# A change to a kernel

A Trainium2 kernel in raw Bass. Each change is traced through the code before it is run; then its result is given, and at the end why.

## The inputs

From the reference program:

~~~python
kernel_name = 'mk_audio_tower_d1_tok_audfeat1024_r4_c34dae'
~~~

The reference program's inputs, by name, type and shape:

~~~text
x: float32 [16, 750, 256]
L0_tok_conv_w: float32 [256, 256, 2]
L0_tok_conv_b: float32 [256]
L0_tok_fusion_ln_w: float32 [256]
L0_tok_fusion_ln_b: float32 [256]
L0_tok_final_ln_w: float32 [256]
L0_tok_final_ln_b: float32 [256]
L0_attn_Wqkv: float32 [256, 768]
L0_attn_bqkv: float32 [768]
L0_attn_Wproj: float32 [256, 256]
L0_attn_bproj: float32 [256]
L0_attn_w1: float32 [1, 32]
L0_attn_b1: float32 [32]
L0_attn_w2: float32 [32, 16]
L0_attn_b2: float32 [16]
L0_attn_c_param: float32 []
L0_attn_L_multiplier: float32 []
L0_ffn_Wq: float32 [16, 256, 16]
L0_ffn_Wk: float32 [16, 256, 16]
L0_ffn_Wv: float32 [16, 256, 16]
L0_ffn_gate_W: float32 [256, 8]
L0_ffn_W1: float32 [8, 256, 1024]
L0_ffn_b1: float32 [8, 1024]
L0_ffn_W2: float32 [8, 1024, 256]
L0_ffn_b2: float32 [8, 256]
L0_ffn_ln1_g: float32 [256]
L0_ffn_ln1_b: float32 [256]
L0_ffn_ln2_g: float32 [256]
L0_ffn_ln2_b: float32 [256]
~~~

## The kernel

This version passes the check below. Parts that the changes do not touch are left out, as marked.

~~~python
import concourse.bass as bass
from concourse import mybir
from concourse.alu_op_type import AluOpType as ALU
from contextlib import ExitStack
F32 = mybir.dt.float32
BF16 = mybir.dt.bfloat16
I32 = mybir.dt.int32
U32 = mybir.dt.uint32
ACT = mybir.ActivationFunctionType
AX_X = mybir.AxisListType.X
B, T_IN, C = 16, 750, 256
T = T_IN // 2
R = 125
NT = T // R
TILES = B * NT
KC = C // 128
H = 16
HD = C // H
W = 32
E = 8
FF = 4 * C
SEG = [R * i * (i + 1) // 2 for i in range(NT + 1)]
# ... lines 23 to 26 left out
Q_PARTS = [0, 0, 0, 1, 1, 2]
K_PARTS = [0, 1, 2, 0, 1, 0]
STACK = len(Q_PARTS) * HD
def count(b, per, c):
    i, off = b
    const = off * per + c
    return const if i is None else i * (2 * per) + const
def wait(eng, sem, value):
    if not isinstance(value, int) or value > 0:
        eng.wait_ge(sem, value)
def wait_alone(eng, *pairs):
    pairs = [(sem, value) for sem, value in pairs if not isinstance(value, int) or value > 0]
    if any(not isinstance(value, int) for _, value in pairs):
        pairs = [(sem, value if isinstance(value, int) else eng.to_reg(value)) for sem, value in pairs]
        eng.wait_ge(pairs[0][0], 1)
    for sem, value in pairs:
        eng.wait_ge(sem, value)
def batches(eng, body, first=2, last=0):
# ... lines 45 to 47 left out
        for par in range(2):
# ... lines 49 to 55 left out
def before(b, n=1):
    return (b[0], b[1] - n)
def rows(b, j=0, n=1):
    at = count(b, NT, j)
    return slice(at, at + n) if isinstance(at, int) else bass.ds(at, n)
def row(b, j):
    at = count(b, NT, j)
    return at
# ... lines 64 to 71 left out
    def sb(self, name, shape, dt=F32):
        return self.ctx.enter_context(self.nc.sbuf_tensor(f"{self.tag}_{name}", shape, dt))
# ... lines 74 to 78 left out
def constants(nc, mem):
    ident = mem.sb("ident", [128, 128])
# ... lines 81 to 93 left out
def tokenize(nc, ident, neghalf, eps, hid, x, conv_w, conv_b, g_fuse, b_fuse, g_fin, b_fin):
    with ExitStack() as ctx:
# ... lines 96 to 100 left out
        xT = m.sb("xT", [128, 2, 2 * KC, R])
# ... lines 102 to 104 left out
        mv = m.sb("mv", [R, 2, NT, 2])
        ve = m.sb("ve", [R, 2, NT])
        rs = m.sb("rs", [R, 2, NT])
# ... lines 108 to 134 left out
        def _(pe):
            pe.wait_ge(consts_in, 96)
            w_ck = w_in[:, :, :].rearrange("p o (c k) -> p o c k", k=2)
            for k in range(2):
                for c in range(KC):
# ... lines 140 to 142 left out
                    for o in range(KC):
                        mm = pe.transpose(p_wt[:, o * 128:(o + 1) * 128],
# ... lines 145 to 147 left out
            def convolve(b, par):
                wait(pe, x_in[par], half_count(b, 16, 16))
                for j in range(NT):
                    q = (par * NT + j) % 2
                    wait(pe, xt_ready, count(b, NT, j - 1))
                    for k in range(2 * KC):
                        mm = pe.transpose(p_xt[q][:, k, 0:R], xin[:, par, j, k * 128:(k + 1) * 128],
# ... lines 155 to 158 left out
                    for k in range(2 * KC):
                        mm = pe.matmul(p_y[q][0:R, 0:C], xT[:, q, k, :], w_sb[:, k, :],
# ... lines 161 to 216 left out
        def _(pool):
            def over_tiles(v):
                return v[:, :].rearrange("p (a c) -> p a c", a=1).to_broadcast([R, NT, C])
            def gains(b, par):
                def rstd(mv, ve, rs, aggr, eps_done, rstd_done):
# ... lines 222 to 232 left out
                hb = hid[:, rows(b, 0, NT), :]
# ... lines 234 to 238 left out
def fire_bias(nc, bias, nd_dram, bias_dram, w1, b1, w2, b2, c_param, l_mult):
    G = 4
    PR = 128 // G
    STEP = 4
    CH = STEP * CAUSAL
    NMM = CH // 500
    with ExitStack() as ctx:
# ... lines 246 to 270 left out
        def _(sp):
# ... lines 272 to 283 left out
            for n in range(N + 1):
                if n < N:
                    if n >= 2:
                        sp.wait_ge(hidden_done, n - 1)
                    for g in range(G):
                        src = nd_dram[g * PR + n * STEP:g * PR + (n + 1) * STEP, :].rearrange("(a r) c -> a (r c)", a=1)
                        sp.dma_start(nd_w[g * W:(g + 1) * W, n % 2, :],
                                     src.to_broadcast([W, CH])).then_inc(nd_in[n % 2], 16)
                if n >= 1:
                    sp.wait_ge(out_done, NMM * n)
                    at = (n - 1) * STEP
# ... lines 295 to 334 left out
        def _(dve):
# ... lines 336 to 338 left out
            dve.tensor_scalar(pos[:, :], pos[:, :], BIAS_EPS, None, ALU.add).then_inc(pos_eps, 1)
# ... lines 340 to 346 left out
            for n in range(N):
                if n >= 2:
                    dve.wait_ge(stored[n % 2], 16 * G * (n // 2))
                for k in range(NMM):
                    u = n * NMM + k
                    dve.wait_ge(mm_done, u + 1)
                    dve.tensor_scalar(outb[:, n % 2, k * 500:(k + 1) * 500], pb[u % 4][:, 0:500], b2c[:, 0:1], None,
                                      ALU.add).then_inc(out_done, 1)
# ... lines 355 to 365 left out
def attention(nc, ident, neghalf, eps, hid, first, wq_in, wk_in, wv_in, scale, bias, tail):
    tag = "a" if first else "f"
    with ExitStack() as ctx:
        m = Memory(nc, ctx, tag)
        XW = NT * R
        wqk = m.sb("wqk", [128, KC, 2 * C])
        wv = m.sb("wv", [128, KC, C])
        wo = m.sb("wo", [128, KC, C]) if first else None
        wg = None if first else m.sb("wg", [128, KC, E])
        qkb = m.sb("qkb", [128, 2 * KC])
        vb = m.sb("vb", [R, C])
        ob = m.sb("ob", [R, C])
        ob2 = None if first else m.sb("ob2", [R, C])
        st = m.sb("st", [R, NT, 6])
# ... lines 380 to 393 stand in the diff
        pr = m.sb("pr", [R, 2, CAUSAL])
        pT = m.sb("pT", [R, 2, CAUSAL])
        oT = m.sb("oT", [128, XW])
        rden = m.sb("rden", [R, NT, 4])
        y = m.sb("y", [R, 2, NT, C])
        yT = xT if first else m.sb("yT", [128, KC, XW])
        p_s = [[m.ps(f"p_s{n}{u}", [128, 512]) for u in range(2)] for n in range(2)]
        p_t = [m.ps(f"p_t{u}", [128, 512]) for u in range(2)]
# ... lines 402 to 408 stand in the diff
        S2 = {} if first else {n: m.sem(n) for n in ("stats_y", "aggr_y", "eps_y", "rstd_y", "normed_y", "gained",
                                                     "shifted", "summed", "resid_added", "wqkv_zero")}
        stacked = [m.sem(f"stacked{n}") for n in range(2)]
        y_out = [m.sem(f"y_out{n}") for n in range(2)]
        h_out = [m.sem(f"h_out{n}") for n in range(2)]
        if not first:
# ... lines 415 to 420 stand in the diff
            for k in range(KC):
                for n, w_ in enumerate((wq_in, wk_in, wv_in)):
                    dst = wv[:, k, :] if n == 2 else w_stage[k][:, n * C:(n + 1) * C]
                    if not first:
                        dst = dst.rearrange("p (h d) -> p h d", d=HD)
                    sp.dma_start(dst, w_(k)).then_inc(S["consts_in"], 16)
            tail["load"](sp, qkb, vb, ob, ob2, wo, wg, S["consts_in"])
            def stacks(b, par):
                for blk in range(2 * KC):
                    n = blk % 2
                    wait_alone(sp, (S["part2"], count(b, 2 * KC, blk + 1)),
                                   (S["scored"], count(b, 2 * H, -2 * H)))
                    to, parts = (qs, Q_PARTS) if blk < KC else (ks, K_PARTS)
# ... lines 434 to 440 stand in the diff
                    wait_alone(sp, (S2["summed"], count(pb, 1, 1)))
                    sp.dma_start(tail["y_rows"][:, rows(pb, 0, NT), :], y[:, 1 - par, :, :]).then_inc(y_out[1 - par], 16)
                if prologue:
                    stacks((b[0], b[1] + 1), 1 - par)
                if epilogue and not first:
                    wait_alone(sp, (S2["resid_added"], count(pb, 1, 1)))
                    sp.dma_start(tail["h_rows"][:, rows(pb, 0, NT), :], hid[:, rows(pb, 0, NT), :]
                                 ).then_inc(h_out[1 - par], 16)
            run_batches(sp, lambda: stacks((None, 0), 0), body)
            if not first:
                sp.wait_ge(S2["summed"], B)
                sp.dma_start(tail["y_rows"][:, (B - 1) * NT:B * NT, :], y[:, 1, :, :]).then_inc(y_out[1], 16)
                sp.wait_ge(S2["resid_added"], B)
                sp.dma_start(tail["h_rows"][:, (B - 1) * NT:B * NT, :],
                             hid[:, (B - 1) * NT:B * NT, :]).then_inc(h_out[1], 16)
                for n in range(2):
                    sp.wait_ge(y_out[n], 16 * B // 2)
                    sp.wait_ge(h_out[n], 16 * B // 2)
        @block.tensor
        def _(pe):
            shared = {}
            def take_bank():
                if "by" in shared:
                    wait(pe, *shared["by"])
# ... lines 465 to 473 stand in the diff
                take_bank()
                wait(pe, S["xt_ready"], count(b, KC, KC))
                for k in range(KC):
                    mm = pe.matmul(p_m[:, 0:XW], wqk[:, k, blk * 128:(blk + 1) * 128], xT[:, k, :],
# ... lines 478 to 490 stand in the diff
                        wait(pe, stacked[n], count(b, 16 * KC * STACK // HD, 16 * KC * STACK // HD))
                for u, tiles in enumerate(((0, 1), (2,))):
                    wait(pe, S["biased"], count(b, H * NT, NT * (h - 2) + tiles[-1] + 1))
                    for i in tiles:
                        o = SEG[i] if u == 0 else 0
                        mm = pe.matmul(p_s[h % 2][u][0:R, o:o + R * (i + 1)], qs[par][:, h, i * R:(i + 1) * R],
                                       ks[par][:, h, 0:R * (i + 1)], start=True, stop=True)
                    mm.then_inc(S["scored"], 1)
            def transpose_probs(b, par, h):
                if h < 0:
                    b, par, h = before(b), 1 - par, h + H
                    if b[0] is None and b[1] < 0:
# ... lines 503 to 505 left out
                for i in range(NT):
                    mm = pe.transpose(p_t[0][0:R, i * R:(i + 1) * R], pr[:, h % 2, SEG[i]:SEG[i] + R], ident[0:R, 0:R])
                mm.then_inc(S["pt_full"], 1)
                wait(pe, S["pty_ready"], count(b, H, h))
                for o, (i, s) in enumerate(((1, 1), (2, 1), (2, 2))):
                    mm = pe.transpose(p_t[1][0:R, o * R:(o + 1) * R], pr[:, h % 2, SEG[i] + s * R:SEG[i] + (s + 1) * R],
                                      ident[0:R, 0:R])
                mm.then_inc(S["pt_full"], 1)
            def weigh(b, par, h):
                if h < 0:
                    b, par, h = before(b), 1 - par, h + H
                    if b[0] is None and b[1] < 0:
                        return
                q = h % 4
# ... lines 520 to 531 stand in the diff
                take_bank()
                wait(pe, S["o_evac"], count(b, H // 4, g + 1))
                for j in range(NT):
                    mm = pe.transpose(p_m[0:R, j * 128:(j + 1) * 128], oT[:, j * R:(j + 1) * R], ident[:, :])
                mm.then_inc(S["o_back"], 1)
                shared["by"] = (S["y_ready"], count(b, H // 4, g + 1))
            def y_transpose(b, par, k):
                take_bank()
                if first:
                    wait(pe, S["y_ready"], count(b, H // 4, H // 4))
                else:
                    wait(pe, S2["summed"], count(b, 1, 1))
                for j in range(NT):
# ... lines 545 to 558 stand in the diff
                for j in range(NT):
                    for k in range(KC):
                        mm = pe.matmul(p_m[0:R, j * E:(j + 1) * E], yT[:, k, j * R:(j + 1) * R], wg[:, k, :],
                                       start=(k == 0), stop=(k == KC - 1))
                mm.then_inc(S["out_full"], 1)
# ... lines 564 to 585 stand in the diff
                        if n == 2:
                            outputs_back(before(b), 1 - par, 3)
                        for step, arg in epi.get(n, []):
                            step(before(b), 1 - par, arg)
                    for step, arg in own(n):
                        step(b, par, arg)
                    if prologue:
                        for step, arg in pro.get(n, []):
                            step((b[0], b[1] + 1), 1 - par, arg)
# ... lines 595 to 600 stand in the diff
            run_batches(pe, start, body)
            b, par = (None, B - 1), 1
            transpose_probs(b, par, H - 1)
            weigh(b, par, H - 2)
# ... lines 605 to 643 stand in the diff
                    if i != 1:
                        wait_alone(dve, (S["scored"], count(b, 2 * H, 2 * h + u + 1)))
                    if i == 0:
                        wait_alone(dve, (S["exped"], count(b, NT * H, NT * (h - 1))))
                    dve.tensor_tensor_reduce(out=sc[:, h % 2, SEG[i]:SEG[i + 1]],
                                             in0=p_s[h % 2][u][0:R, o:o + R * (i + 1)], in1=bias(h, i),
                                             scale=-1.0, scalar=BIG, op0=ALU.add, op1=ALU.min,
                                             accum_out=nmx[:, h % 2, i:i + 1]).then_inc(S["biased"], 1)
            def probs_back(b, par, h):
                if h < 0:
                    b, par, h = before(b), 1 - par, h + H
                    if b[0] is None and b[1] < 0:
                        return
                wait(dve, S["pt_full"], count(b, 2 * H, 2 * h + 1))
                wait(dve, S["weighed"], count(b, H, h - 1))
                dve.tensor_copy(pT[:, h % 2, 0:XW], p_t[0][0:R, 0:XW]).then_inc(S["ptx_ready"], 1)
            def normalize(b, par, g):
                wait(dve, S["o_back"], count(b, H // 4, g + 1))
                o = p_m[0:R, 0:NT * 128].rearrange("p (j q v) -> p j q v", j=NT, q=4)
                wait(dve, S["y_ready"], count(b, H // 4, g))
                dve.reciprocal(rden[:, :, :], o[:, :, :, HD]).then_inc(S["recip"], 1)
                wait(dve, S["recip"], count(b, H // 4, g + 1))
                if first:
                    wait(dve, S["yt_full"], count(b, KC, -KC))
                else:
                    wait(dve, S["yt_full"], count(b, KC, -KC))
                    wait(dve, S2["resid_added"], count(b, 1, -1))
                    wait(dve, y_out[par], half_count(b, 16, 0))
                dst = y[:, par, :, g * 4 * HD:(g + 1) * 4 * HD].rearrange("p j (q d) -> p j q d", q=4)
# ... lines 673 to 681 stand in the diff
                for j in range(NT):
                    dve.bn_stats(y_st[:, j, :], y[:, par, j, :]).then_inc(S2["stats_y"], 1)
                for j in range(NT):
                    wait_alone(dve, (S2["stats_y"], count(b, NT, j + 1)))
                    dve.bn_aggr(y_mv[:, j, :], y_st[:, j, :]).then_inc(S2["aggr_y"], 1)
            def y_scale(b, par, _):
                wait(dve, S2["rstd_y"], count(b, 1, 1))
                for j in range(NT):
                    dve.tensor_scalar(y[:, par, j, :], y[:, par, j, :], y_mv[:, j, 0:1], y_rs[:, j:j + 1],
                                      ALU.subtract, ALU.mult).then_inc(S2["normed_y"], 1)
            def keep_logits(b, par, _):
# ... lines 693 to 724 stand in the diff
                    for n in range(2 * KC):
                        dve.tensor_copy(wqk[:, k, n * 128:(n + 1) * 128].rearrange("p (d h) -> p d h", d=HD),
                                        w_stage[k][:, n * 128:(n + 1) * 128].rearrange("p (h d) -> p d h", d=HD)
                                        ).then_inc(S["wqk_ready"], 1)
# ... lines 729 to 757 stand in the diff
                wait(act, S["qk_full"], count(b, 2 * KC, blk + 1))
                wait(act, S["part2"], count(b, 2 * KC, blk - 1))
                act.activation(f[:, n, :], p_m[:, 0:XW], ACT.Identity, bias=qkb[:, blk:blk + 1],
                               scale=(scale if blk < KC else 1.0)).then_inc(S["f_ready"], 1)
            def exponentiate(b, par, h):
                for i in range(NT):
                    wait(act, S["biased"], count(b, NT * H, NT * h + i + 1))
                    if i == 0:
                        wait(act, S["pt_full"], count(b, 2 * H, 2 * (h - 1)))
                    act.activation(pr[:, h % 2, SEG[i]:SEG[i + 1]], sc[:, h % 2, SEG[i]:SEG[i + 1]], ACT.Exp,
                                   bias=nmx[:, h % 2, i:i + 1], scale=-1.0).then_inc(S["exped"], 1)
            def probs_back(b, par, h):
                if h < 0:
                    b, par, h = before(b), 1 - par, h + H
                    if b[0] is None and b[1] < 0:
                        return
                wait(act, S["pt_full"], count(b, 2 * H, 2 * h + 2))
                wait(act, S["weighed"], count(b, H, h - 1))
                act.activation(pT[:, h % 2, XW:2 * XW], p_t[1][0:R, 0:XW], ACT.Copy).then_inc(S["pty_ready"], 1)
            def outputs_out(b, par, g):
                wait(act, S["weighed"], count(b, H, 4 * g + 4))
                wait(act, S["o_back"], count(b, H // 4, g))
# ... lines 780 to 806 stand in the diff
                for n in range(H):
                    for step, arg in pro.get(n, []):
                        step((None, 0), 0, arg)
# ... lines 810 to 822 stand in the diff
                                 (S["normed"], count(b, NT, 0)))
                pool.tensor_tensor(rs[:, :], ve[:, :], neghalf[0:R, :], ALU.pow).then_inc(S["rstd"], 1)
# ... lines 825 to 841 stand in the diff
                wait_alone(pool, (S2["aggr_y"], count(b, NT, NT)))
                pool.tensor_tensor(y_ve[:, :], y_mv[:, :, 1], eps[0:R, :], ALU.add).then_inc(S2["eps_y"], 1)
                wait_alone(pool, (S2["eps_y"], count(b, 1, 1)),
                                 (S2["normed_y"], count(b, NT, 0)))
                pool.tensor_tensor(y_rs[:, :], y_ve[:, :], neghalf[0:R, :], ALU.pow).then_inc(S2["rstd_y"], 1)
            def gain(b, par, _):
                yb = y[:, par, :, :]
                wait_alone(pool, (S2["normed_y"], count(b, NT, NT)))
                pool.tensor_tensor(yb, yb, over_tiles(ob), ALU.mult).then_inc(S2["gained"], 1)
                wait_alone(pool, (S2["gained"], count(b, 1, 1)))
                pool.tensor_tensor(yb, yb, over_tiles(ob2), ALU.add).then_inc(S2["shifted"], 1)
                wait_alone(pool, (S2["shifted"], count(b, 1, 1)))
                pool.tensor_tensor(yb, yb, xn[:, par, :, :], ALU.add).then_inc(S2["summed"], 1)
            def add_residual(b, par, _):
# ... lines 856 to 872 stand in the diff
                if not first:
# ... lines 874 to 885 stand in the diff
            run_batches(pool, start, body)
            for n in range(H):
                for step, arg in epi.get(n, []):
                    step((None, B - 1), 1, arg)
def run_batches(eng, start, body):
# ... lines 891 to 893 left out
    with eng.Fori(0, (B - 4) // 2) as i:
        for par in range(2):
# ... lines 896 to 898 left out
def attend(nc, ident, neghalf, eps, hid, bias, wqkv, bqkv, wproj, bproj):
    def load(sp, qkb, vb, ob, ob2, wo, wg, consts_in):
        for n in range(2 * KC):
            sp.dma_start(qkb[:, n:n + 1], bqkv[n * 128:(n + 1) * 128].rearrange("(h d a) -> d h a", d=HD, a=1),
                         allow_slow_non_contiguous=True).then_inc(consts_in, 16)
        for vec, sb in ((bqkv[2 * C:3 * C], vb), (bproj, ob)):
            sp.dma_start(sb[:, :], vec.rearrange("(a c) -> a c", a=1).to_broadcast([R, C])).then_inc(consts_in, 16)
        sp.dma_start(wo[:, :, :], wproj.rearrange("(k p) n -> p k n", p=128)).then_inc(consts_in, 16)
# ... lines 907 to 909 left out
def attend_in_ffn(nc, ident, neghalf, eps, hid, logits, y_dram, h_dram, wq, wk, wv, gate_w, g1, b1):
    with ExitStack() as ctx:
# ... lines 912 to 923 left out
        def load(sp, qkb, vb, ob, ob2, wo, wg, consts_in):
            for vec, sb in ((g1, ob), (b1, ob2)):
                sp.dma_start(sb[:, :], vec.rearrange("(a c) -> a c", a=1).to_broadcast([R, C])).then_inc(consts_in, 16)
            sp.dma_start(wg[:, :, :], gate_w.rearrange("(k p) n -> p k n", p=128)).then_inc(consts_in, 16)
# ... lines 928 to 934 left out
SLOT = 128
SLOT_TILES = (2 * N_TOK + E * (SLOT - 1)) // SLOT
# ... lines 937 to 968 left out
def route(nc, logits, weights, expert_of, y_dram, slots_dram, load_weights):
    with ExitStack() as ctx:
        m = Memory(nc, ctx, "route")
        GE = TILES * E
        NC_ = -(-N_TOK // SLOT)
# ... lines 974 to 987 left out
        steps = m.sb("steps", [128, E, NC_])
# ... lines 989 to 1060 left out
            def step(ins):
                ins.then_inc(dve_step, 1)
                n_steps[0] += 1
                dve.wait_ge(dve_step, n_steps[0])
# ... lines 1065 to 1112 left out
def split_biases(nc, b1, b2, b1s, b2s, ones3):
    with ExitStack() as ctx:
        m = Memory(nc, ctx, "bsp")
        WID = FF + C
        raw = m.sb("raw", [E, WID])
        part = [m.sb(f"part{n}", [E, WID], BF16) for n in range(3)]
        loaded, cut, rest, ones_set, moved = (m.sem(n) for n in ("loaded", "cut", "rest", "ones_set", "moved"))
# ... lines 1120 to 1139 left out
def slot_tiles(eng, body):
    first, last = 2, 1 + (SLOT_TILES - 3) % 2
# ... lines 1142 to 1144 left out
        for par in range(2):
# ... lines 1146 to 1148 left out
def experts(nc, ident, w1, w2, b1s, b2s, ones3, expert_of, slots_dram, out_dram, weights_in, n_weights):
    FT = FF // 128
    HALF = FF // 2
    with ExitStack() as ctx:
# ... lines 1153 to 1155 left out
        xT = m.sb("xT", [128, 2, KC, SLOT])
        hid = m.sb("hid", [SLOT, 2, FF])
# ... lines 1158 to 1163 left out
        xt_full, xt_ready, h_full, h_ready, ht_full, ht0_ready, ht1_ready, y_full, y_ready, ids_ready = (
            m.sem(n) for n in ("xt_full", "xt_ready", "h_full", "h_ready", "ht_full", "ht0_ready", "ht1_ready",
                               "y_full", "y_ready", "ids_ready"))
# ... lines 1167 to 1170 left out
        def at(b, width=1, per=1):
# ... lines 1172 to 1181 left out
        def _(pe):
            def expert(t):
                return pe.value_load(expert_of[0:1, at(t)], min_val=0, max_val=E - 1)
            def transpose_x(t, par):
                wait(pe, x_in[par], half_count(t, 16, 16))
                wait(pe, xt_ready, count(t, 1, 0))
                for k in range(KC):
                    mm = pe.transpose(p_x[:, k * 128:(k + 1) * 128], xin[:, par, k * 128:(k + 1) * 128], ident[:, :])
# ... lines 1190 to 1200 left out
            def transpose_h(t, par):
                for n, evac in enumerate((ht0_ready, ht1_ready)):
                    wait(pe, h_ready, count(t, 2, n + 1))
                    wait(pe, evac, count(t, 1, 0))
                    for f in range(FT // 2):
                        at_ = (n * FT // 2 + f) * 128
                        mm = pe.transpose(p_t[n][:, f * 128:(f + 1) * 128], hid[:, par, at_:at_ + 128], ident[:, :])
# ... lines 1208 to 1244 left out
        def _(dve):
# ... lines 1246 to 1249 left out
            def x_back(t, par):
# ... lines 1251 to 1282 left out
def combine(nc, neghalf, eps, weights, moe_dram, h_dram, out, g2, b2):
    with ExitStack() as ctx:
        m = Memory(nc, ctx, "comb")
        gain, shift = m.sb("gain", [R, C]), m.sb("shift", [R, C])
# ... lines 1287 to 1289 left out
        st, mv = m.sb("st", [R, 2, NT, 6]), m.sb("mv", [R, 2, NT, 2])
        ve, rs = m.sb("ve", [R, 2, NT]), m.sb("rs", [R, 2, NT])
        consts_in, weighted, mixed, stats, aggr, eps_added, rstd, normed, gained, shifted, summed = (
            m.sem(n) for n in ("consts_in", "weighted", "mixed", "stats", "aggr", "eps_added", "rstd", "normed",
                               "gained", "shifted", "summed"))
# ... lines 1295 to 1346 left out
        def _(pool):
            def over_tiles(v):
                return v[:, :].rearrange("p (a c) -> p a c", a=1).to_broadcast([R, NT, C])
# ... lines 1350 to 1397 left out
        ident, neghalf, eps = constants(nc, m)
# ... lines 1399 to 1431 left out
~~~

## The check

Each version is built for the chip and then run in the instruction-level simulator with its race detector on. The run must end, and the outputs must be finite and agree with the reference within bounds. A version can fail by a data race, a semaphore race, a deadlock, NaN or inf, wrong values, a read of memory that it has not written, or a refusal by the build. The simulator fills memory that was never written with NaN and refuses most reads of bytes that still belong to an earlier tile.

## Change 1, to the kernel above

~~~diff
--- before.py
+++ after.py
@@ -380,14 +380,16 @@
         mv = m.sb("mv", [R, NT, 2])
         ve = m.sb("ve", [R, NT])
         rs = m.sb("rs", [R, NT])
-        xn = m.sb("xn", [R, 2, NT, C])
+        XB = 1 if first else 2
+        xn = m.sb("xn", [R, XB, NT, C])
         xT = m.sb("xT", [128, KC, XW])
         f = m.sb("f", [128, 2, XW])
         w_stage = [v[:, :, :].rearrange("p a t -> p (a t)") for v in (f, xT)]
-        part = [m.sb(f"part{n}", [128, 2, XW], BF16) for n in range(3)]
+        part = [m.sb(f"part{n}", [128, 2 * KC, XW], BF16) for n in range(3)]
         qs = [m.sb(f"qs{n}", [STACK, H, XW], BF16) for n in range(2)]
         ks = [m.sb(f"ks{n}", [STACK, H, XW], BF16) for n in range(2)]
-        VW = 32
+        VW = HD + 1
+        OR = 32
         vx = [m.sb(f"vx{n}", [R, NT, H, VW]) for n in range(2)]
         sc = m.sb("sc", [R, 2, CAUSAL])
         nmx = m.sb("nmx", [R, 2, NT])
@@ -402,7 +404,7 @@
         p_o = m.ps("p_o", [128, 512])
         p_m = m.ps("p_m", [128, 512])
         S = {n: m.sem(n) for n in (
-            "consts_in", "ones_set", "no_bias", "wqk_ready", "bias_scaled", "stats", "aggr", "eps_added", "rstd", "normed", "xt_full", "xt_ready",
+            "consts_in", "ones_set", "gaps_zeroed", "no_bias", "wqk_ready", "bias_scaled", "stats", "aggr", "eps_added", "rstd", "normed", "xt_full", "xt_ready",
             "qk_full", "f_ready", "part0", "residual1", "part1", "part2", "v_full", "v_ready", "scored", "biased",
             "exped", "pt_full", "ptx_ready", "pty_ready", "weighed", "o_evac", "o_back", "recip", "y_ready",
             "yt_full", "yt_ready", "out_full", "out_added", "tail_done")}
@@ -415,6 +417,8 @@
             y_st, y_mv = m.sb("y_st", [R, NT, 6]), m.sb("y_mv", [R, NT, 2])
             y_ve, y_rs = m.sb("y_ve", [R, NT]), m.sb("y_rs", [R, NT])
         N_CONST = tail["n_const"]
+        PAIRS = [range(j, min(j + 2, NT)) for j in range(0, NT, 2)]
+        NP = len(PAIRS)
         block = ctx.enter_context(nc.Block())
         @block.sync
         def _(sp):
@@ -434,7 +438,7 @@
                     at = blk % KC * (H // KC)
                     for r, c in enumerate(parts):
                         sp.dma_start(to[par][r * HD:(r + 1) * HD, at:at + H // KC, :],
-                                     part[c][:, n, :]).then_inc(stacked[n], 16)
+                                     part[c][:, blk, :]).then_inc(stacked[n], 16)
             def body(b, par, prologue, epilogue):
                 if epilogue and not first:
                     pb = before(b)
@@ -465,9 +469,9 @@
             def x_transpose(b, par, k):
                 take_bank()
                 wait(pe, S["normed"], count(b, NT, NT))
-                wait(pe, S["v_full"], count(b, NT, 0))
-                for j in range(NT):
-                    mm = pe.transpose(p_m[:, j * R:(j + 1) * R], xn[:, par, j, k * 128:(k + 1) * 128], ident[0:R, 0:R])
+                wait(pe, S["v_full"], count(b, NP, 0))
+                for j in range(NT):
+                    mm = pe.transpose(p_m[:, j * R:(j + 1) * R], xn[:, par % XB, j, k * 128:(k + 1) * 128], ident[0:R, 0:R])
                 mm.then_inc(S["xt_full"], 1)
                 shared["by"] = (S["xt_ready"], count(b, KC, k + 1))
             def qk_project(b, par, blk):
@@ -478,13 +482,14 @@
                                    start=(k == 0), stop=(k == KC - 1))
                 mm.then_inc(S["qk_full"], 1)
                 shared["by"] = (S["f_ready"], count(b, 2 * KC, blk + 1))
-            def v_project(b, par, j):
+            def v_project(b, par, p):
                 take_bank()
-                for k in range(KC):
-                    mm = pe.matmul(p_m[0:R, 0:C], xT[:, k, j * R:(j + 1) * R], wv[:, k, :],
-                                   start=(k == 0), stop=(k == KC - 1))
+                for n, j in enumerate(PAIRS[p]):
+                    for k in range(KC):
+                        mm = pe.matmul(p_m[0:R, n * C:(n + 1) * C], xT[:, k, j * R:(j + 1) * R], wv[:, k, :],
+                                       start=(k == 0), stop=(k == KC - 1))
                 mm.then_inc(S["v_full"], 1)
-                shared["by"] = (S["v_ready"], count(b, NT, j + 1))
+                shared["by"] = (S["v_ready"], count(b, NP, p + 1))
             def score(b, par, h):
                 if h == 0:
                     for n in range(2):
@@ -520,12 +525,12 @@
                 if q == 0:
                     wait(pe, S["o_evac"], count(b, H // 4, h // 4))
                 if h == 0:
-                    wait(pe, S["v_ready"], count(b, NT, NT))
+                    wait(pe, S["v_ready"], count(b, NP, NP))
                 wait(pe, S["ptx_ready"], count(b, H, h + 1))
                 wait(pe, S["pty_ready"], count(b, H, h + 1))
                 for s in range(NT):
                     at = (0, XW, 2 * XW - R)[s]
-                    mm = pe.matmul(p_o[q * VW:(q + 1) * VW, s * R:XW], vx[par][:, s, h, :],
+                    mm = pe.matmul(p_o[q * OR:q * OR + VW, s * R:XW], vx[par][:, s, h, :],
                                    pT[:, h % 2, at:at + XW - s * R], start=(s == 0), stop=(s == NT - 1))
                 mm.then_inc(S["weighed"], 1)
             def outputs_back(b, par, g):
@@ -545,14 +550,15 @@
                     mm = pe.transpose(p_m[:, j * R:(j + 1) * R], y[:, par, j, k * 128:(k + 1) * 128], ident[0:R, 0:R])
                 mm.then_inc(S["yt_full"], 1)
                 shared["by"] = (S["yt_ready"], count(b, KC, k + 1))
-            def out_project(b, par, j):
+            def out_project(b, par, p):
                 take_bank()
                 wait(pe, S["yt_ready"], count(b, KC, KC))
-                for k in range(KC):
-                    mm = pe.matmul(p_m[0:R, 0:C], yT[:, k, j * R:(j + 1) * R], wo[:, k, :],
-                                   start=(k == 0), stop=(k == KC - 1))
+                for n, j in enumerate(PAIRS[p]):
+                    for k in range(KC):
+                        mm = pe.matmul(p_m[0:R, n * C:(n + 1) * C], yT[:, k, j * R:(j + 1) * R], wo[:, k, :],
+                                       start=(k == 0), stop=(k == KC - 1))
                 mm.then_inc(S["out_full"], 1)
-                shared["by"] = (S["out_added"], count(b, NT, j + 1))
+                shared["by"] = (S["out_added"], count(b, NP, p + 1))
             def gate(b, par, _):
                 take_bank()
                 wait(pe, S["yt_ready"], count(b, KC, KC))
@@ -564,22 +570,18 @@
                 shared["by"] = (S["out_added"], count(b, 1, 1))
             def own(n):
                 return {6: [(outputs_back, 0)], 10: [(outputs_back, 1)], 14: [(outputs_back, 2)]}.get(n, [])
-            if first:
-                epi = {3: [(y_transpose, 0)], 4: [(y_transpose, 1)], 5: [(out_project, 0), (out_project, 1)],
-                       6: [(out_project, 2)]}
-                pro = {7: [(x_transpose, 0)], 8: [(x_transpose, 1), (qk_project, 0)], 9: [(qk_project, 1)],
-                       10: [(qk_project, 2)], 11: [(qk_project, 3)], 12: [(v_project, 0)], 13: [(v_project, 1)],
-                       15: [(v_project, 2)]}
-            else:
-                epi = {9: [(y_transpose, 0)], 10: [(y_transpose, 1)], 11: [(gate, 0)]}
-                pro = {7: [(x_transpose, 0)], 8: [(x_transpose, 1), (qk_project, 0)], 9: [(qk_project, 1)],
-                       10: [(qk_project, 2)], 11: [(qk_project, 3)], 12: [(v_project, 0)], 13: [(v_project, 1)],
-                       15: [(v_project, 2)]}
+            pro = {1: [(x_transpose, 0)], 3: [(x_transpose, 1)], 4: [(qk_project, 0)], 5: [(qk_project, 1)],
+                   7: [(qk_project, 2)], 8: [(qk_project, 3)], 9: [(v_project, 0)], 11: [(v_project, 1)]}
+            epi = {12: [(y_transpose, 0)], 13: [(y_transpose, 1)], 15: [(out_project, 1) if first else (gate, 0)]}
+            epi_early = {15: [(out_project, 0)]} if first else {}
             def body(b, par, prologue, epilogue):
                 if b[0] is not None:
-                    shared["by"] = (S["v_ready"], count(b, NT, NT))
+                    shared["by"] = (S["out_added"], count(before(b, 2), NP if first else 1, NP if first else 1))
                 for n in range(H):
                     score(b, par, n)
+                    if epilogue:
+                        for step, arg in epi_early.get(n, []):
+                            step(before(b), 1 - par, arg)
                     transpose_probs(b, par, n - 1)
                     weigh(b, par, n - 2)
                     if epilogue:
@@ -595,6 +597,7 @@
             def start():
                 pe.wait_ge(S["consts_in"], 16 * N_CONST)
                 pe.wait_ge(S["wqk_ready"], 2 * KC * KC)
+                pe.wait_ge(S["gaps_zeroed"], 1)
                 for n in range(H):
                     for step, arg in pro.get(n, []):
                         step((None, 0), 0, arg)
@@ -605,39 +608,42 @@
             weigh(b, par, H - 1)
             outputs_back(b, par, 3)
             for n in range(H):
-                for step, arg in epi.get(n, []):
+                for step, arg in epi_early.get(n, []) + epi.get(n, []):
                     step(b, par, arg)
         @block.vector
         def _(dve):
-            def norm_stats(b, par):
+            def norm_stats(b, par, _):
                 for j in range(NT):
                     dve.bn_stats(st[:, j, :], hid[:, row(b, j), :]).then_inc(S["stats"], 1)
                 for j in range(NT):
                     wait_alone(dve, (S["stats"], count(b, NT, j + 1)))
                     dve.bn_aggr(mv[:, j, :], st[:, j, :]).then_inc(S["aggr"], 1)
-            def norm_scale(b, par):
+            def norm_scale(b, par, _):
                 wait(dve, S["rstd"], count(b, 1, 1))
-                wait(dve, S["xt_full"], count(b, KC, -KC))
+                wait(dve, S["xt_full"], count(b, KC, 0 if first else -KC))
                 if not first:
                     wait(dve, S2["summed"], count(b, 1, -1))
                 for j in range(NT):
-                    dve.tensor_scalar(xn[:, par, j, :], hid[:, row(b, j), :], mv[:, j, 0:1], rs[:, j:j + 1],
+                    dve.tensor_scalar(xn[:, par % XB, j, :], hid[:, row(b, j), :], mv[:, j, 0:1], rs[:, j:j + 1],
                                       ALU.subtract, ALU.mult).then_inc(S["normed"], 1)
             def first_part(b, par, blk):
                 n = blk % 2
                 wait(dve, S["f_ready"], count(b, 2 * KC, blk + 1))
                 free_part(dve, b, blk)
-                dve.tensor_copy(part[0][:, n, :], f[:, n, :]).then_inc(S["part0"], 1)
+                dve.tensor_copy(part[0][:, blk, :], f[:, n, :]).then_inc(S["part0"], 1)
             def second_part(b, par, blk):
                 n = blk % 2
                 wait(dve, S["residual1"], count(b, 2 * KC, blk + 1))
                 free_part(dve, b, blk)
-                dve.tensor_copy(part[1][:, n, :], f[:, n, :]).then_inc(S["part1"], 1)
-            def values(b, par, j):
-                wait(dve, S["v_full"], count(b, NT, j + 1))
+                dve.tensor_copy(part[1][:, blk, :], f[:, n, :]).then_inc(S["part1"], 1)
+            def values(b, par, p):
+                wait(dve, S["v_full"], count(b, NP, p + 1))
                 wait(dve, S["weighed"], count(b, H, -H))
-                dve.tensor_tensor(vx[par][:, j, :, 0:HD], p_m[0:R, 0:C].rearrange("p (h d) -> p h d", d=HD),
-                                  vb[:, :].rearrange("p (h d) -> p h d", d=HD), ALU.add).then_inc(S["v_ready"], 1)
+                k = len(PAIRS[p])
+                dve.tensor_tensor(vx[par][:, PAIRS[p][0]:PAIRS[p][0] + k, :, 0:HD],
+                                  p_m[0:R, 0:k * C].rearrange("p (j h d) -> p j h d", h=H, d=HD),
+                                  vb[:, :].rearrange("p (a h d) -> p a h d", a=1, d=HD).to_broadcast([R, k, H, HD]),
+                                  ALU.add).then_inc(S["v_ready"], 1)
             def add_bias(b, par, h):
                 for i in range(NT):
                     u, o = (0, SEG[i]) if i < 2 else (1, 0)
@@ -673,9 +679,11 @@
                 dve.tensor_tensor(dst, o[:, :, :, 0:HD],
                                   rden[:, :, :].rearrange("p j (q a) -> p j q a", a=1).to_broadcast([R, NT, 4, HD]),
                                   ALU.mult).then_inc(S["y_ready"], 1)
-            def add_output(b, par, j):
-                wait(dve, S["out_full"], count(b, NT, j + 1))
-                dve.tensor_tensor(hid[:, row(b, j), :], p_m[0:R, 0:C], hid[:, row(b, j), :],
+            def add_output(b, par, p):
+                k = len(PAIRS[p])
+                hb = hid[:, rows(b, PAIRS[p][0], k), :]
+                wait(dve, S["out_full"], count(b, NP, p + 1))
+                dve.tensor_tensor(hb, p_m[0:R, 0:k * C].rearrange("p (j c) -> p j c", c=C), hb,
                                   ALU.add).then_inc(S["out_added"], 1)
             def y_stats(b, par, _):
                 wait(dve, S["y_ready"], count(b, H // 4, H // 4))
@@ -693,32 +701,32 @@
                 wait(dve, S["out_full"], count(b, 1, 1))
                 dve.tensor_copy(tail["logits"][:, rows(b, 0, NT), :],
                                 p_m[0:R, 0:NT * E].rearrange("p (j e) -> p j e", e=E)).then_inc(S["out_added"], 1)
-            if first:
-                epi = {5: [(add_output, 0), (add_output, 1)], 6: [(add_output, 2)]}
-            else:
-                epi = {3: [(y_stats, 0)], 4: [(y_scale, 0)], 11: [(keep_logits, 0)]}
-            pro = {8: [(first_part, 0)], 9: [(second_part, 0), (first_part, 1)], 10: [(second_part, 1), (first_part, 2)],
-                   11: [(second_part, 2), (first_part, 3)], 12: [(second_part, 3), (values, 0)], 13: [(values, 1)],
-                   15: [(values, 2)]}
+            epi_start = {3: [(normalize, 3)]}
+            epi_mid = {15: [(add_output, 0)]} if first else {}
+            epi = {15: [(add_output, 1)]} if first else {3: [(y_stats, 0)], 5: [(y_scale, 0)], 15: [(keep_logits, 0)]}
+            own = {7: [(normalize, 0)], 11: [(normalize, 1)], 15: [(normalize, 2)]}
+            pro_start = {0: [(norm_stats, 0)], 1: [(norm_scale, 0)], 10: [(values, 0)], 12: [(values, 1)]}
+            pro = {5: [(first_part, 0)], 6: [(second_part, 0), (first_part, 1)], 7: [(second_part, 1)],
+                   8: [(first_part, 2)], 9: [(second_part, 2), (first_part, 3)], 10: [(second_part, 3)]}
             def body(b, par, prologue, epilogue):
+                nxt, last = (b[0], b[1] + 1), before(b)
+                def steps(table, at, p):
+                    for step, arg in table:
+                        step(at, p, arg)
                 for n in range(H):
+                    if prologue:
+                        steps(pro_start.get(n, []), nxt, 1 - par)
+                    if epilogue:
+                        steps(epi_start.get(n, []), last, 1 - par)
+                    steps(own.get(n, []), b, par)
                     add_bias(b, par, n)
+                    if epilogue:
+                        steps(epi_mid.get(n, []), last, 1 - par)
                     probs_back(b, par, n - 1)
                     if epilogue:
-                        if n == 2:
-                            normalize(before(b), 1 - par, 3)
-                        for step, arg in epi.get(n, []):
-                            step(before(b), 1 - par, arg)
-                    if n in (6, 10, 14):
-                        normalize(b, par, (n - 6) // 4)
+                        steps(epi.get(n, []), last, 1 - par)
                     if prologue:
-                        nb, np_ = (b[0], b[1] + 1), 1 - par
-                        if n == 4:
-                            norm_stats(nb, np_)
-                        if n == 6:
-                            norm_scale(nb, np_)
-                        for step, arg in pro.get(n, []):
-                            step(nb, np_, arg)
+                        steps(pro.get(n, []), nxt, 1 - par)
             def start():
                 dve.wait_ge(S["consts_in"], 16 * N_CONST)
                 for k in range(KC):
@@ -729,29 +737,26 @@
                 if not first:
                     dve.wait_ge(S["no_bias"], 2)
                 dve.tensor_scalar(qkb[:, 0:KC], qkb[:, 0:KC], scale, None, ALU.mult).then_inc(S["bias_scaled"], 1)
-                dve.wait_ge(S["ones_set"], 4)
-                norm_stats((None, 0), 0)
-                norm_scale((None, 0), 0)
+                dve.memset(p_o[:, :], 0.0).then_inc(S["gaps_zeroed"], 1)
+                dve.wait_ge(S["ones_set"], 2)
                 for n in range(H):
-                    for step, arg in pro.get(n, []):
+                    for step, arg in pro_start.get(n, []) + pro.get(n, []):
                         step((None, 0), 0, arg)
             def free_part(eng, b, blk):
-                n = blk % 2
-                wait(eng, stacked[n], count(b, 16 * KC * STACK // HD, 16 * STACK // HD * (blk // 2)))
+                wait(eng, stacked[blk % 2], count(b, 16 * KC * STACK // HD, 16 * STACK // HD * (blk // 2 + 1 - KC)))
             run_batches(dve, start, body)
             b, par = (None, B - 1), 1
             probs_back(b, par, H - 1)
-            normalize(b, par, 3)
             for n in range(H):
-                for step, arg in epi.get(n, []):
+                for step, arg in epi_start.get(n, []) + epi_mid.get(n, []) + epi.get(n, []):
                     step(b, par, arg)
         @block.scalar
         def _(act):
             def x_back(b, par, k):
                 wait(act, S["xt_full"], count(b, KC, k + 1))
                 if first:
-                    wait(act, S["out_full"], count(b, NT, -NT))
-                wait(act, S["v_full"], count(b, NT, 0))
+                    wait(act, S["out_full"], count(b, NP, -NP))
+                wait(act, S["v_full"], count(b, NP, 0))
                 act.activation(xT[:, k, :], p_m[:, 0:XW], ACT.Copy).then_inc(S["xt_ready"], 1)
             def qk_back(b, par, blk):
                 n = blk % 2
@@ -780,27 +785,26 @@
                 act.activation(oT[:, :], p_o[:, 0:XW], ACT.Copy).then_inc(S["o_evac"], 1)
             def y_back(b, par, k):
                 wait(act, S["yt_full"], count(b, KC, k + 1))
-                wait(act, S["out_full"], count(b, NT if first else 1, 0))
-                if first:
-                    wait(act, S["v_full"], min(count(b, NT, 2 * NT), B * NT) if b[0] is None else count(b, NT, 2 * NT))
+                wait(act, S["out_full"], count(b, NP if first else 1, 0))
+                if first and (b[0] is not None or b[1] < B - 2):
+                    wait(act, S["v_full"], count(b, NP, 3 * NP))
                 act.activation(yT[:, k, :], p_m[:, 0:XW], ACT.Copy).then_inc(S["yt_ready"], 1)
-            epi = {3: [(y_back, 0)], 4: [(y_back, 1)]} if first else {9: [(y_back, 0)], 10: [(y_back, 1)]}
-            pro = {7: [(x_back, 0)], 8: [(x_back, 1), (qk_back, 0)], 9: [(qk_back, 1)], 10: [(qk_back, 2)],
-                   11: [(qk_back, 3)]}
+            epi = {2: [(outputs_out, 3)], 13: [(y_back, 0)], 14: [(y_back, 1)]}
+            own = {6: [(outputs_out, 0)], 10: [(outputs_out, 1)], 14: [(outputs_out, 2)]}
+            pro = {2: [(x_back, 0)], 4: [(x_back, 1)], 5: [(qk_back, 0)], 6: [(qk_back, 1)], 8: [(qk_back, 2)],
+                   9: [(qk_back, 3)]}
             def body(b, par, prologue, epilogue):
                 for n in range(H):
-                    exponentiate(b, par, n)
-                    probs_back(b, par, n - 1)
                     if epilogue:
-                        if n == 1:
-                            outputs_out(before(b), 1 - par, 3)
                         for step, arg in epi.get(n, []):
                             step(before(b), 1 - par, arg)
-                    if n in (5, 9, 13):
-                        outputs_out(b, par, (n - 5) // 4)
+                    for step, arg in own.get(n, []):
+                        step(b, par, arg)
                     if prologue:
                         for step, arg in pro.get(n, []):
                             step((b[0], b[1] + 1), 1 - par, arg)
+                    exponentiate(b, par, n)
+                    probs_back(b, par, n - 1)
             def start():
                 act.wait_ge(S["bias_scaled"], 1)
                 act.wait_ge(S["wqk_ready"], 2 * KC * KC)
@@ -810,13 +814,12 @@
             run_batches(act, start, body)
             b, par = (None, B - 1), 1
             probs_back(b, par, H - 1)
-            outputs_out(b, par, 3)
             for n in range(H):
                 for step, arg in epi.get(n, []):
                     step(b, par, arg)
         @block.gpsimd
         def _(pool):
-            def root(b, par):
+            def root(b, par, _):
                 wait_alone(pool, (S["aggr"], count(b, NT, NT)))
                 pool.tensor_tensor(ve[:, :], mv[:, :, 1], eps[0:R, :], ALU.add).then_inc(S["eps_added"], 1)
                 wait_alone(pool, (S["eps_added"], count(b, 1, 1)),
@@ -825,17 +828,17 @@
             def residual(b, par, blk):
                 n = blk % 2
                 wait_alone(pool, (S["part0"], count(b, 2 * KC, blk + 1)))
-                pool.tensor_tensor(f[:, n, :], f[:, n, :], part[0][:, n, :], ALU.subtract).then_inc(S["residual1"], 1)
+                pool.tensor_tensor(f[:, n, :], f[:, n, :], part[0][:, blk, :], ALU.subtract).then_inc(S["residual1"], 1)
             def third_part(b, par, blk):
                 n = blk % 2
                 wait_alone(pool, (S["part1"], count(b, 2 * KC, blk + 1)),
-                                 (stacked[n], count(b, 16 * KC * STACK // HD, 16 * STACK // HD * (blk // 2))))
-                pool.tensor_tensor(part[2][:, n, :], f[:, n, :], part[1][:, n, :],
+                                 (stacked[n], count(b, 16 * KC * STACK // HD, 16 * STACK // HD * (blk // 2 + 1 - KC))))
+                pool.tensor_tensor(part[2][:, blk, :], f[:, n, :], part[1][:, blk, :],
                                    ALU.subtract).then_inc(S["part2"], 1)
             def over_tiles(v):
                 return v[:, :].rearrange("p (a c) -> p a c", a=1).to_broadcast([R, NT, C])
             def output_bias(b, par, _):
-                wait_alone(pool, (S["out_added"], count(b, NT, NT)))
+                wait_alone(pool, (S["out_added"], count(b, NP, NP)))
                 hb = hid[:, rows(b, 0, NT), :]
                 pool.tensor_tensor(hb, hb, over_tiles(ob), ALU.add).then_inc(S["tail_done"], 1)
             def root_y(b, par, _):
@@ -856,17 +859,15 @@
                 wait_alone(pool, (S2["summed"], count(b, 1, 1)))
                 hb = hid[:, rows(b, 0, NT), :]
                 pool.tensor_tensor(hb, hb, y[:, par, :, :], ALU.add).then_inc(S2["resid_added"], 1)
-            epi = {7: [(output_bias, 0)]} if first else {3: [(root_y, 0)], 4: [(gain, 0)], 13: [(add_residual, 0)]}
-            pro = {9: [(residual, 0), (third_part, 0)], 10: [(residual, 1), (third_part, 1)],
-                   11: [(residual, 2), (third_part, 2)], 12: [(residual, 3), (third_part, 3)]}
+            epi = {15: [(output_bias, 0)]} if first else {3: [(root_y, 0)], 7: [(gain, 0)], 13: [(add_residual, 0)]}
+            pro = {0: [(root, 0)], 5: [(residual, 0)], 6: [(third_part, 0), (residual, 1)], 7: [(third_part, 1)],
+                   8: [(residual, 2)], 9: [(third_part, 2), (residual, 3)], 10: [(third_part, 3)]}
             def body(b, par, prologue, epilogue):
                 for n in range(H):
                     if epilogue:
                         for step, arg in epi.get(n, []):
                             step(before(b), 1 - par, arg)
                     if prologue:
-                        if n == 5:
-                            root((b[0], b[1] + 1), 1 - par)
                         for step, arg in pro.get(n, []):
                             step((b[0], b[1] + 1), 1 - par, arg)
             def start():
@@ -874,12 +875,8 @@
                     pool.memset(qkb[:, :], 0.0).then_inc(S["no_bias"], 1)
                     pool.memset(vb[:, :], 0.0).then_inc(S["no_bias"], 1)
                 for n in range(2):
-                    pool.memset(vx[n][:, :, :, HD:VW], 0.0).then_inc(S["ones_set"], 1)
-                pool.wait_ge(S["ones_set"], 2)
-                for n in range(2):
-                    pool.memset(vx[n][:, :, :, HD:HD + 1], 1.0).then_inc(S["ones_set"], 1)
+                    pool.memset(vx[n][:, :, :, HD:VW], 1.0).then_inc(S["ones_set"], 1)
                 pool.wait_ge(S["consts_in"], 16 * N_CONST)
-                root((None, 0), 0)
                 for n in range(H):
                     for step, arg in pro.get(n, []):
                         step((None, 0), 0, arg)
~~~

### Trace

1. The diff, in order.
- Tiles: `XB` makes `xn` single-buffered when `first`. `part` grows to 2*KC slots, `VW` becomes 17, and `OR = 32`.
- Semaphores and constants: `gaps_zeroed` is new. `PAIRS` is [0,1],[2], so `NP` is 2.
- SP: `stacks` reads `part[c][:, blk, :]`.
- PE: `x_transpose` reads `xn[:, par % XB]`. `v_project` and `out_project` work in pairs in `p_m`. `weigh` writes 17 rows per quadrant of `p_o`. The step tables move: x at 1 and 3, qk at 4 to 8, v at 9 and 11, y at 12 and 13, out or gate at 15. The loop's `shared["by"]` is now on `out_added`.
- DVE: new tables (norm at 0 and 1, normalize 3 at 3, add_output at 15), paired `values` and `add_output`, the `p_o` memset, and a new `free_part` count.
- ACT: x_back at 2 and 4, y_back at 13 and 14, waits changed to `NP`.
- Pool: root at 0, gain at 7, output_bias at 15, and one memset of ones.

2. Space per partition. The two `vx` shrink from 3*16*32*4 = 6144 to 3*16*17*4 = 3264 bytes each, saving 5760. The three `part` grow by 2*375*2 = 1500 each, adding 4500. `xn` saves 3072 when `first`. Both variants shrink.

3. Does the pair in `p_m` stay within a bank and keep its sums? 2*256 fp32 is 512 columns, exactly 2 KiB. The `start` of n=1 clears the has_written bits of the whole bank, but the group n=0 has finished by then. The Trainium skill (PSUM page) says only bits are cleared, not data. The sums stand.

4. Gaps of `p_o`. Rows 17..31 of each quadrant are no longer written by matmuls, yet `outputs_out` copies `p_o[:, 0:XW]`. `dve.memset(p_o[:, :], 0.0)` fills them, and PE waits `gaps_zeroed` in `start`. ACT reads only after `weighed`, which follows. The gap bytes are finite and ordered. The one-column memset `HD:VW` to 1.0 supplies the row sum that `o[:, :, :, HD]` reads.

5. `values` operands. Output `[R, k, 16, 16]`, input `p_m` split as (j h d), and `vb` with a zero-step j. The shapes agree for k=2 and k=1. `v_ready` rises NP times per batch, matching `count(b, NP, NP)`.

6. `free_part` and the stacked counts. For batch 1, blk 0: 192 + 96*(0+1-2) = 96. Blocks 0 and 2 of batch 0 both raise `stacked[0]`, and both may be in flight, so could 96 be met by a mixture? DVE reaches `first_part` of batch 1 at n=5 of body 0, after `add_bias` waited `scored`. PE issued that score only after `stacked[n]` reached 192. All of batch 0 has landed by then, so the mixture does no harm.

7. PE bank hand-over in the loop. Body b ends with `out_project(before(b), 1)`, whose reader raises `out_added` to (b-1)*2+2. The next body b+1 sets `count(before(b+1, 2), 2, 2)`, which is the same number. For `not first`, the gate gives (b-1)+1, again equal. How the last bodies after the loop evaluate a value carried out of it depends on lines left out.

8. Body 0, no epilogue.
- ACT `outputs_out` 0 at n=6 waits weighed 4, and PE reaches `weigh(3)` at n=5.
- DVE `normalize` 0 at n=7 needs `o_back` from PE n=6.
- DVE `values` 0 at n=10 needs PE n=9.
- `x_back` of batch 1 waits `out_full` for count((None,1),2,-2) = 0, so nothing.

No cycle appears in body 0.

9. Body 1, `first`. ACT has `pro = {2: [(x_back, 0)], ...}` and calls it with b = (None, 2). Its line is `wait(act, S["out_full"], count(b, NP, -NP))`, that is 2*2-2 = 2. Who makes `out_full` reach 2? Only `out_project(0, 0)` and `out_project(0, 1)`, batch 0's pair. PE runs both in the epilogue of body 1 at n=15 (`epi_early` and `epi`).

10. Could PE get there while ACT waits at n=2? `out_project` first waits `S["yt_ready"], count(b, KC, KC)` = 2 for batch 0. `yt_ready` is raised by `y_back` of batch 0, which ACT issues at n=13 and 14 of body 1, behind the blocked `x_back` in the same stream. The Trainium skill (PSUM page) calls ScalarE's queue strict FIFO, so nothing overtakes. The cycle is closed: x_back(2) waits out_project(0), which waits y_back(0), which sits behind x_back(2). ACT also never issues `exponentiate` for n=2 of body 1.

11. Is the number perhaps right under the old placement? There `y_back` sat at 3 and 4, `out_project` at 5 and 6, and `x_back` at 7 or later, so batch m-2's output was projected before x_back(m). The change reverses that order within one body. The `y_back` wait moved to `3 * NP` to follow the reversal: for last = 0 it is 6, batches 0..2, consistent with x(2) going first. The `x_back` wait kept one batch of lag, so the two waits require opposite orders of the shared buffer `yT = xT`. For a general body k the value is 2(k+1)-2 = 2k, batches through k-1, again work of n=15 of body k.

12. The second attention, `not first`, on DVE. `norm_scale` of batch 2 now sits at n=1 of body 1 and waits `S2["summed"], count(b, 1, -1)` = 1. `summed` 1 comes from Pool's `gain(0)` at n=7, which needs `normed_y` from DVE's `y_scale(0)` at n=5 of the same body. DVE would have to pass n=1 first. Here too the wait precedes its own producer; before, `norm_scale` was at n=6 and `y_scale` at 4. This is a second, independent cycle, met later in the program.

13. Remaining places. For `first`, DVE `norm_scale` waits `xt_full` at count(2, KC, 0) = 4, meaning batches 0 and 1 are transposed, done in body 0. This is correct for a single `xn`. ACT `outputs_out` 3 at n=2 waits `weighed` 16, which PE gives at n=1 after ACT's `probs_back` at n=0. Both close.

14. Weighing. No race or illegal operand shows up before body 1 of the first attention. The ACT wait of step 9 is certain on every schedule, because the awaited increments depend on later instructions of the same queue. Step 12 would stop the second attention likewise. The run is forecast to hang.

Verdict before the run: it deadlocks (chance of passing: 3 in 100).

### Result

The version deadlocked.

~~~text
DeadlockException: Deadlock detected!
simulate(): machine quiescent with 6 timeline(s) still parked — deadlock:
  Core 0: PE waits for ACT, ACT waits for PE.
  The program has branches, so an instruction said to be still to come may never run.
  Core 0: PE is stuck at I-1935 (EventSemaphore, just before kernel.py:540): a_xt_ready (Sem114) is 4 and must be >= 5. ACT I-6110 (Activation, kernel.py:760) would add 1, but comes 1 instruction after I-6109, where ACT is stuck; 7 more instructions would add to it.
  Core 0: ACT is stuck at I-6109 (EventSemaphore, just before kernel.py:760): a_out_full (Sem136) is 0 and must be >= 2. PE I-2235 (Matmult, kernel.py:558) would add 1, but comes 221 instructions after I-1935, where PE is stuck; 11 more instructions would add to it.
  Core 0: SP is stuck at I-1327 (EventSemaphore, just before kernel.py:440): a_part2 (Sem120) is 8 and must be >= 9. PL I-7516 (TensorTensor, kernel.py:836) would add 1, but comes 2 instructions after I-7513, where PL is stuck; 15 more instructions would add to it.
  Core 0: PL is stuck at I-7513 (TensorTensor, kernel.py:831): a_part0 (Sem117) is 8 and must be >= 9. DVE I-4394 (TensorCopy, kernel.py:633) would add 1, but comes 31 instructions after I-4361, where DVE is stuck; 15 more instructions would add to it.
  Core 0: DVE is stuck at I-4361 (EventSemaphore, just before kernel.py:670): a_o_back (Sem131) is 3 and must be >= 4. PE I-1938 (Matmult, kernel.py:540) would add 1, but comes 3 instructions after I-1935, where PE is stuck; 20 more instructions would add to it.
~~~

## Trying a fix

Steps 9 to 11 found it: ACT's parked `a_out_full` 0 >= 2 is `x_back(2)`, PE's `a_xt_ready` 4 >= 5 its consumer. `x_back` needs two batches of lag, `-2 * NP`. Step 12's `summed` cycle is mended too, by later prologue tables when `not first` and by `y_scale` moved from 5 to 4.

~~~diff
--- before.py
+++ after.py
@@ -574,4 +574,7 @@
                    7: [(qk_project, 2)], 8: [(qk_project, 3)], 9: [(v_project, 0)], 11: [(v_project, 1)]}
             epi = {12: [(y_transpose, 0)], 13: [(y_transpose, 1)], 15: [(out_project, 1) if first else (gate, 0)]}
+            if not first:
+                pro = {5: [(x_transpose, 0)], 7: [(x_transpose, 1)], 8: [(qk_project, 0)], 9: [(qk_project, 1)],
+                       11: [(qk_project, 2)], 12: [(qk_project, 3)], 13: [(v_project, 0), (v_project, 1)]}
             epi_early = {15: [(out_project, 0)]} if first else {}
             def body(b, par, prologue, epilogue):
@@ -704,9 +707,12 @@
             epi_start = {3: [(normalize, 3)]}
             epi_mid = {15: [(add_output, 0)]} if first else {}
-            epi = {15: [(add_output, 1)]} if first else {3: [(y_stats, 0)], 5: [(y_scale, 0)], 15: [(keep_logits, 0)]}
+            epi = {15: [(add_output, 1)]} if first else {3: [(y_stats, 0)], 4: [(y_scale, 0)], 15: [(keep_logits, 0)]}
             own = {7: [(normalize, 0)], 11: [(normalize, 1)], 15: [(normalize, 2)]}
             pro_start = {0: [(norm_stats, 0)], 1: [(norm_scale, 0)], 10: [(values, 0)], 12: [(values, 1)]}
             pro = {5: [(first_part, 0)], 6: [(second_part, 0), (first_part, 1)], 7: [(second_part, 1)],
                    8: [(first_part, 2)], 9: [(second_part, 2), (first_part, 3)], 10: [(second_part, 3)]}
+            if not first:
+                pro_start = {4: [(norm_stats, 0)], 5: [(norm_scale, 0)], 14: [(values, 0), (values, 1)]}
+                pro = {n + 4: todo for n, todo in pro.items()}
             def body(b, par, prologue, epilogue):
                 nxt, last = (b[0], b[1] + 1), before(b)
@@ -756,5 +762,5 @@
                 wait(act, S["xt_full"], count(b, KC, k + 1))
                 if first:
-                    wait(act, S["out_full"], count(b, NP, -NP))
+                    wait(act, S["out_full"], count(b, NP, -2 * NP))
                 wait(act, S["v_full"], count(b, NP, 0))
                 act.activation(xT[:, k, :], p_m[:, 0:XW], ACT.Copy).then_inc(S["xt_ready"], 1)
@@ -794,4 +800,6 @@
             pro = {2: [(x_back, 0)], 4: [(x_back, 1)], 5: [(qk_back, 0)], 6: [(qk_back, 1)], 8: [(qk_back, 2)],
                    9: [(qk_back, 3)]}
+            if not first:
+                pro = {n + 4: todo for n, todo in pro.items()}
             def body(b, par, prologue, epilogue):
                 for n in range(H):
@@ -863,4 +871,6 @@
             pro = {0: [(root, 0)], 5: [(residual, 0)], 6: [(third_part, 0), (residual, 1)], 7: [(third_part, 1)],
                    8: [(residual, 2)], 9: [(third_part, 2), (residual, 3)], 10: [(third_part, 3)]}
+            if not first:
+                pro = {n + 4: todo for n, todo in pro.items()}
             def body(b, par, prologue, epilogue):
                 for n in range(H):
~~~

`x_back(m)` now awaits output projections through batch m-3, issued one body earlier; `y_back` already awaits the matching `v_full`. In the second attention `y_scale` at 4 and Pool's `gain` at 7 precede what depends on `norm_scale` at 5, and `gate` stays the last user of `p_m`. No bytes are added. The new interleaving of `y_transpose` and `qk_project` at 12, and the bank value carried out of the loop, are the remaining risks. Chance of passing: 77 in 100.

The patched version passed the check.

The pass confirms the new lag and the moved tables together; no hunk was tested alone, and the patched version was not run on a chip. The lag cures the hang. For the second cycle, the patch takes back part of the early placement: when `not first`, the next batch's prologue starts four steps later, with `x_transpose` at 5 and 7, against 1 and 3 in change 1 and 7 and 8 before it.

## Why change 1 failed

The deciding rule, from the code and the message: no wait may need an increment that depends on a later instruction of its own stream. Before the change, `y_back` and `out_project` stood ahead of `x_back` in each body, so a lag of one batch was safe. The same rule decides step 12's cycle on DVE, which no run reached.

A chip would hang too. The Trainium skill (Debugging Trainium Hangs) lists an unsatisfiable set of semaphore waits as a cause of hangs.

The trace in hindsight. The forecast was right, and steps 9 to 11 decided it. PE parks earlier than step 10's loop, in `outputs_back` at n=2, because `x_transpose` left `shared["by"]` on the `xt_ready` that ACT holds back; step 10's loop is also real.

Step 13 is false in "batches 0 and 1 are transposed, done in body 0": batch 0's transposes run in `start`, batch 1's in body 0; the total 4 stands.

Step 7 left the value carried out of the loop to left-out lines; the patched version passed with the loop's `shared["by"]` line as change 1 left it. Step 12's second cycle was not reached in the failing run, and the patched version does not have it: `y_scale` at n=4 comes before `norm_scale` at n=5.

To carry over. When steps of a software pipeline are moved so that a buffer's next writer comes before its previous user in the same body, recompute the batch lag in both of their waits. For each wait, check that its producer does not depend on a later instruction of the waiting engine's own stream.
